# A change to a kernel

A Trainium2 kernel in raw Bass. Each change is traced through the code before it is run; then its result is given, and at the end why.

## The inputs

From the reference program:

~~~python
kernel_name = 'mk_seq_preln_d1_jaxref_r8_4bca52'
_drawn_inputs = setup_inputs
def setup_inputs(seed: int=0):
    np.random.seed(seed)
    _w = jnp.asarray
    def _L0_attn_setup():
        import jax, jax.numpy as jnp
        import numpy as np
        ROPE_BASE = 10000.0
        def _rope_tables(T, head_dim, dtype):
            inv_freq = 1.0 / ROPE_BASE ** (jnp.arange(0, head_dim, 2, dtype=jnp.float32) / head_dim)
            freqs = jnp.arange(T, dtype=jnp.float32)[:, None] * inv_freq[None, :]
            freqs = jnp.repeat(freqs, 2, axis=-1)
            return (jnp.cos(freqs).astype(dtype), jnp.sin(freqs).astype(dtype))
        def _rotate_half(x):
            x = x.reshape(x.shape[:-1] + (-1, 2))
            x1, x2 = (x[..., 0], x[..., 1])
            return jnp.stack((-x2, x1), axis=-1).reshape(x.shape[:-2] + (-1,))
        def _apply_rope(x, cos, sin):
            return x * cos[None, None] + _rotate_half(x) * sin[None, None]
        key = jax.random.key(seed)
        k1, k2, k3 = jax.random.split(key, 3)
        B, T, C = (4, 256, 128)
        x = jax.random.normal(k1, (B, T, C), dtype=jnp.float32)
        W_attn = jax.random.normal(k2, (C, 3 * C), dtype=jnp.float32) * 0.02
        W_proj = jax.random.normal(k3, (C, C), dtype=jnp.float32) * 0.02
        return {'x': x, 'W_attn': W_attn, 'W_proj': W_proj}
    _L0_attn_in = _L0_attn_setup()
    def _L0_ffn_setup():
        import jax, jax.numpy as jnp
        import numpy as np
        from jax.scipy.special import logsumexp
        EPS = 1e-06
        SINKHORN_ITERS = 8
        TEMPERATURE = 1.0
        def sinkhorn(logits):
            t = jnp.log(jnp.clip(logits, EPS)) / TEMPERATURE
            for _ in range(SINKHORN_ITERS):
                t = t - logsumexp(t, axis=-2, keepdims=True)
                t = t - logsumexp(t, axis=-1, keepdims=True)
            return jnp.exp(t)
        key = jax.random.key(seed)
        k1, k2, k3 = jax.random.split(key, 3)
        b, n, d, e, h = (4, 512, 128, 8, 1)
        x = jax.random.normal(k1, (b, n, d), dtype=jnp.float32)
        gate_w = jax.random.normal(k2, (h, d, e), dtype=jnp.float32)
        experts = jax.random.normal(k3, (e, d, d), dtype=jnp.float32) * 0.02
        return {'x': x, 'gate_w': gate_w, 'experts': experts}
    _L0_ffn_in = _L0_ffn_setup()
    _d = {'L0_attn_x': _L0_attn_in['x'], 'L0_attn_W_attn': _L0_attn_in['W_attn'], 'L0_attn_W_proj': _L0_attn_in['W_proj'], 'L0_ffn_gate_w': _L0_ffn_in['gate_w'], 'L0_ffn_experts': _L0_ffn_in['experts']}
    _x0 = _d['L0_attn_x']
    _d['L0_attn_x'] = jax.random.normal(jax.random.fold_in(jax.random.key(seed), 1), (8, 512, 128), dtype=_x0.dtype)
    del _x0
    return _d
def setup_inputs(seed=0):
    import zlib
    import numpy as np
    out = dict(_drawn_inputs(seed))
    spreads = {}
    factors = {'L0_attn_W_attn': 5.65, 'L0_attn_W_proj': 3.685}
    for name, (base, spread) in spreads.items():
        noise = np.random.default_rng([zlib.crc32(name.encode()), seed]).standard_normal(out[name].shape)
        drawn = base * np.exp(spread * noise) if base else spread * noise
        out[name] = jnp.asarray(drawn.astype(out[name].dtype))
    for name, factor in factors.items():
        out[name] = (out[name] * factor).astype(out[name].dtype)
    return out
~~~

## The kernel

This version passes the check below. Parts that the changes do not touch are left out, as marked.

~~~python
import numpy as np
import concourse.bass as bass
from concourse import mybir
from contextlib import ExitStack
F32 = mybir.dt.float32
F16 = mybir.dt.float16
BF16 = mybir.dt.bfloat16
U32 = mybir.dt.uint32
ACT = mybir.ActivationFunctionType
ALU = mybir.AluOpType
AX = mybir.AxisListType
B, T, C = 8, 512, 128
H, HD = 16, 8
E = 8
P = 128
TB = T // P
PAIRS = H // 2
TOPK = T // E
SINKHORN_ITERS = 8
MID = B * E - 2
LN_EPS = 1e-5
CLIP_EPS = 1e-6
Q_PART = [0, 0, 0, 1, 1, 2]
K_PART = [1, 0, 2, 0, 1, 0]
SLOTS = [[slice(0, 3), slice(3, 5), slice(5, 6)], [slice(1, 6, 2), slice(0, 5, 4), slice(2, 3)]]
PRODUCTS = len(Q_PART)
HEAD_ROWS = len(Q_PART) * HD
ROWS_K = 2 * HEAD_ROWS
MAX_ROW = ROWS_K
ALL_K = MAX_ROW + 4
VS = HD + 1
VKB = H * VS + 32
STEP = [("w", 8), ("n", 0), ("n", 1), ("v", 0), ("u", 0), ("w", 9), ("x", 0), ("u", 1), ("u", 2),
        ("v", 3), ("u", 3), ("mx", 0), ("v", 1), ("v", 2), ("u", 4), ("c", 0), ("x", 1), ("u", 5),
        ("c", 1), ("u", 6), ("c", 2), ("x", 2), ("u", 7), ("c", 3), ("c", 4), ("c", 5), ("x", 3),
        ("ot", 0), ("c", 6), ("u", 8), ("c", 7), ("u", 9), ("x", 4)]
LAST_V = [i for kind, i in STEP if kind == "v"][-1]
EXTRAS = {(0, 1): "xnT n", (0, 2): "q n", (0, 3): "qs n", (0, 4): "k n", (1, 0): "ks n",
          (1, 1): "yT p", (1, 2): "proj p", (1, 3): "v n", (2, 4): "xn2T p", (3, 2): "logits p"}
ROTATE = {(0, "c", 4): 0, (1, "u", 2): 1}
CUT = {(1, "x", 0): (0, 0), (1, "v", 1): (1, 0), (1, "c", 1): (1, 1), (1, "u", 6): (0, 1),
       (1, "x", 3): (1, 2)}
CUT_V = {(1, "c", 4): (0, 2)}
PART_ORDER = [(0, 0), (1, 0), (1, 1), (0, 1), (1, 2), (0, 2)]
SUBTRACT = {(1, "u", 2): (1, 0), (1, "u", 3): (0, 0), (1, "c", 1): (0, 1), (1, "u", 6): (1, 1)}
NORMALIZE = (0, "w", 9)
STATISTICS2 = (2, "w", 9)
RSTD2_AT = (2, "w", 9)
NORMALIZE2 = (2, "u", 6)
UNITS = [[(3, i, 0)] for i in range(4)] + [[(2, i, 0), (0, i, 3 * P)] for i in range(4)] + \
        [[(1, 2 * i, 0), (1, 2 * i + 1, 2 * P)] for i in range(2)]
NU = len(UNITS)
CHUNKS = [[(i, 0, 0)] for i in range(4)] + [[(i, 1, 0), (i, 3, 3 * P)] for i in range(4)] + \
         [[(2 * i, 2, 0), (2 * i + 1, 2, 2 * P)] for i in range(2)]
NC = len(CHUNKS)
AT = {(i, kb): (c, col) for c, parts in enumerate(CHUNKS) for i, kb, col in parts}
BANK = [0, 1, 2, 0, 1, 2, 0, 1, 2, 1]
BACK = [4, 2, 4, 3, 3, 3, 3, 3, 3, 2]
NZ = 8
ZEROED = {0: 2, 1: 6, 3: 6, 2: 8}
# ... lines 61 to 71 left out
MISC = _shared_bank_order()
MISC_START = ["xnT n"]
MISC_END = ["ot3 p", "yT p", "proj p", "xn2T p", "logits p"]
PREV = sum(m.endswith("p") for m in MISC)
NEXT = sum(m.endswith("n") for m in MISC)
DIRECT = 5
STORED = DIRECT * TB
SHARE = [[3], [3], [3], [2, 3], [2, 3]]
OTHERS = [[t for t in range(TB) if t not in own] for own in SHARE]
DENSE_END, DENSE_SINK = 3, SINKHORN_ITERS
def by_now(b):
    return sum(map(len, SHARE[:b + 1])), sum(map(len, OTHERS[:b + 1]))
class Batch:
    def __init__(self, b, par, prev=True, nxt=True, order=MISC):
        self.b, self.par, self.prev, self.nxt = b, par, prev, nxt
# ... lines 87 to 96 left out
    def extra(self, s, x):
        name, _, kind = EXTRAS.get((s, x), "").partition(" ")
        return name if (kind == "n" and self.nxt) or (kind == "p" and self.prev) else None
    def misc(self, name):
        return self.base + self.order.index(name)
def build(nc, x_in, w_qkv, w_swap, w_proj, gate_w, experts, rope, tri, ident, small, out):
    ctx = ExitStack()
    with ctx:
        def sb(name, shape, dt=F32):
            return ctx.enter_context(nc.sbuf_tensor(name, shape, dt))
        def sem(name):
            return ctx.enter_context(nc.semaphore(name))
        YS = sb("YS", [P, 22 * E * C])
        taken = [0]
        def arena(shape, dt=F32, keep=P):
            n = int(np.prod(shape[1:]))
            words = n if dt == F32 else n // 2
            v = YS[:, taken[0]:taken[0] + words]
            taken[0] += words
            v = v if dt == F32 else v.bitcast(dt)
            if len(shape) == 3:
                v = v.rearrange("p (a t) -> p a t", a=shape[1])
            return v
        KZ = [[arena([P, PAIRS, T], BF16) for h in range(2)] for i in range(2)]
        QP = [arena([P, PAIRS, T], BF16) for i in range(2)]
        PT = [arena([P, NC, T]) for i in range(2)]
        assert STORED * E * C <= taken[0] <= 22 * E * C
        WQKV = sb("WQKV", [P, 3 * C])
        WSWAP = sb("WSWAP", [P, 2 * C])
        WPROJ = sb("WPROJ", [P, C])
        WGATE = sb("WGATE", [P, E])
        WEXP = sb("WEXP", [P, E, C])
        ROPE = sb("ROPE", [P, 4, T])
        TRI = sb("TRI", [P, T])
        IDF = sb("IDF", [P, P])
        IDB = sb("IDB", [P, P], BF16)
        SMALL = sb("SMALL", [P, T + 2 * B * E - 2 + E])
        RANKC = sb("RANKC", [P, 2 * B * E - 2], BF16)
        ONES = sb("ONES", [P, P])
        NHALF = sb("NHALF", [P, B * TB])
        ONER = sb("ONER", [2, PAIRS * T], BF16)
        X = sb("X", [P, B * TB, C])
        LG = sb("LG", [P, B * TB, E])
        VP = [sb(f"VP{i}", [P, TB * VKB]) for i in range(2)]
        XN = sb("XN", [P, TB, C])
        XNT = sb("XNT", [P, T])
        ST = sb("ST", [P, B * TB, 6])
        MV = sb("MV", [P, B * TB, 2])
        RSTD = sb("RSTD", [P, B * TB])
        SHIFT = sb("SHIFT", [P, B * TB])
        TC = sb("TC", [P, T])
        TS = sb("TS", [P, T])
        RES = [sb(f"RES{w}", [P, T]) for w in range(2)]
        PARTS = [sb(f"PARTS{w}", [P, 3, T], BF16) for w in range(2)]
        MX = [sb(f"MX{i}", [P, 16]) for i in range(2)]
        NMX = sb("NMX", [P, 8, 2, 2], BF16)
        JUNK = [sb(f"JUNK{i}", [P, T], BF16) for i in range(3)]
        OT = sb("OT", [P, T])
        RSUM = sb("RSUM", [P, TB, 4])
        Y = sb("Y", [P, TB, C])
        YT = sb("YT", [P, T])
# ... lines 158 to 163 left out
        KT = sb("KT", [P, B, TB, E])
        PROD = sb("PROD", [P, 2, TB, B * E // 2])
        GATES = sb("GATES", [P, TB, B, E])
        SCALED = sb("SCALED", [P, B, TB, E])
        RINV = sb("RINV", [P, B * TB])
        RSC = sb("RSC", [P, B * TB])
        CSUM = sb("CSUM", [P, B, E])
        CSC = sb("CSC", [P, B, E])
        GT = [sb(f"GT{i}", [B * E, T]) for i in range(2)]
        TOPV = [sb(f"TOPV{i}", [B * E, 8]) for i in range(2)]
        TOPI = sb("TOPI", [B * E, TOPK], U32)
        TOPF = sb("TOPF", [B * E, 2, TOPK])
        IT = sb("IT", [P, B * E // 2])
        TOKEN = sb("TOKEN", [P, T], F16)
        OH = [sb(f"OH{i}", [P, T], BF16) for i in range(4)]
        RT = sb("RT", [B * E, T])
        KEY = sb("KEY", [P, TB * B, E])
        KMAX = sb("KMAX", [P, B * TB])
        HARD = sb("HARD", [P, B * TB, E])
        OPEN = sb("OPEN", [P, TB * B, E])
        W = sb("W", [P, TB * B * E])
        XS = [sb(f"XS{i}", [P, T]) for i in range(2)]
        WY = [YS[:, E * C * n:E * C * n + E * C].rearrange("p (e c) -> p e c", e=E)
# ... lines 187 to 190 left out
        CHB = ctx.enter_context(nc.psum_tensor("CHB", [P, 3 * T], F32))
        ROWB = ctx.enter_context(nc.psum_tensor("ROWB", [P, 3 * T], F32))
        CH = [CHB[:, T * i:T * i + T] for i in range(3)]
        ROWP = [ROWB[:, T * i:T * i + T] for i in range(3)]
        PVB = ctx.enter_context(nc.psum_tensor("PVB", [P, T], F32))
        MB = ctx.enter_context(nc.psum_tensor("MB", [P, T], F32))
        MBH = MB[:, :].bitcast(BF16)
        MB4 = MB[:, :].rearrange("p (a c) -> p a c", a=TB)
        SUMS = (MB, PVB)
        FIRSTB = ROWP + CH[0:2]
        EXPB = [CHB[:, 0:2 * T], ROWB[:, 0:2 * T]]
        DIRECTB = [(CH[0], CH[1]), (ROWP[0], ROWP[1]), (CH[2], PVB[:, :]), (ROWP[2], MB[:, :])]
        xn2_dram = nc.dram_tensor("xn2_scratch", [B, P, T], F32, kind="Internal").ap()
        scratch = nc.dram_tensor("parts_scratch", [2, 2, PRODUCTS, HD, 2, PAIRS, T], BF16, kind="Internal").ap()
# ... lines 205 to 209 left out
        later_weights = sem("later_weights_loaded")
        first_full = sem("first_projections")
        built = sem("constants_built")
        first_turned = sem("first_turned")
        one_rows = sem("one_rows_loaded")
        rows_ready = sem("score_rows_ready")
        row_max = sem("row_max_done")
        nmax_high = sem("minus_max_high")
        nmax_ready = sem("minus_max_ready")
        chunk_ready = sem("score_chunk_ready")
        exp_done = sem("exp_done")
        causal_done = sem("causal_done")
        pv_done = sem("pv_done")
        pv_copied = sem("pv_copied")
        misc_full = sem("misc_full")
        misc_free = sem("misc_free")
# ... lines 226 to 263 left out
        def batches(eng, one):
            one(Batch(0, 0, prev=False))
            with eng.Fori(1, B - 2, 2) as i:
                one(Batch(i, 1))
                one(Batch(i + 1, 0))
            one(Batch(B - 1, 1, nxt=False))
        def store_part(queue, b, par, w, n):
            queue.wait_ge(part[w], 3 * b + n + 1)
            dst = scratch[w, par][SLOTS[w][n]].rearrange("s d h a t -> (d h a) s t")
            queue.dma_start(dst, PARTS[w][:, n:n + 1, :].to_broadcast([P, dst.shape[1], T])).then_inc(stored[w], 16)
        def load_rows(queue, b, par, w):
            queue.wait_ge(stored[w], 48 * b + 48)
            for h in range(2):
                rows = (QP[par] if w == 0 else KZ[par][h])[:, :, :].rearrange("p a t -> p (a t)")
                queue.dma_start(rows[HEAD_ROWS * h:HEAD_ROWS * h + HEAD_ROWS, :],
                                scratch[w, par, :, :, h].rearrange("s d a t -> (s d) (a t)")).then_inc(loaded[w], 16)
        @block.sync
        def _(sp):
            xv = x_in.rearrange("b (t p) c -> b p t c", p=P)
            Xv = [X[:, TB * b:TB * b + TB, :] for b in range(B)]
            sp.dma_start(Xv[0], xv[0]).then_inc(x_first, 16)
            sp.dma_start(IDF[:, :], ident).then_inc(ident_loaded, 16)
            sp.dma_start(WQKV[:, :], w_qkv).then_inc(weights, 16)
            sp.dma_start(WSWAP[:, :], w_swap).then_inc(weights, 16)
            sp.dma_start(ROPE[:, :, :], rope).then_inc(weights, 16)
            sp.dma_start(TRI[:, :], tri).then_inc(tables, 16)
            sp.dma_start(SMALL[:, :], small).then_inc(tables, 16)
            sp.dma_start(WPROJ[:, :], w_proj).then_inc(later_weights, 16)
            sp.dma_start(WGATE[:, :], gate_w).then_inc(later_weights, 16)
            for b in range(1, B):
                sp.dma_start(Xv[b], xv[b]).then_inc(x_rest, 16)
            sp.dma_start(WEXP[:, :, :], experts.rearrange("e d o -> d e o")).then_inc(later_weights, 16)
            sp.wait_ge(built, 8)
            for i in range(2):
                for h in range(2):
                    r = MAX_ROW + 2 * h
                    sp.dma_start(KZ[i][h][r:r + 2, :, :].rearrange("p a t -> p (a t)"),
                                 ONER[:, :]).then_inc(one_rows, 16)
            for n in range(3):
                store_part(sp, 0, 0, 0, n)
            load_rows(sp, 0, 0, 0)
            def one(bt):
                if bt.nxt:
                    for w, n in PART_ORDER:
                        store_part(sp, bt.b + 1, 1 - bt.par, w, n)
                    if bt.prev:
                        sp.wait_ge(chunk_ready, 4 * NC * bt.b)
                    load_rows(sp, bt.b + 1, 1 - bt.par, 0)
                    load_rows(sp, bt.b + 1, 1 - bt.par, 1)
                if bt.prev:
                    save_xn2(bt)
            def save_xn2(bt):
                sp.wait_ge(misc_free, bt.misc("xn2T") + 1)
                sp.dma_start(xn2_dram[bass.ds(bt.b - 1, 1), :, :].rearrange("a p t -> p (a t)"),
                             XN2S[:, :]).then_inc(xn2_saved, 16)
            batches(sp, one)
            def load_xn2(b):
                sp.dma_start(XS[b % 2][:, :], xn2_dram[b]).then_inc(xs_ready[b % 2], 16)
            sp.wait_ge(xn2_saved, 16 * (B - 1))
            load_xn2(0)
            load_xn2(1)
            save_xn2(Batch(B, 0, order=MISC_END))
            for b in range(2, B):
                sp.wait_ge(y_full, TB * (b - 1))
                if b == B - 1:
                    sp.wait_ge(xn2_saved, 16 * B)
                load_xn2(b)
            for b in list(range(DIRECT, B)) + list(range(DIRECT)):
                if b >= DIRECT:
                    sp.wait_ge(chain, TB * E * (b - DIRECT + 1))
                else:
                    own, others = by_now(b)
                    own = min(own + own % 2, by_now(DIRECT - 1)[0])
                    sp.wait_ge(chain, TB * E * (B - DIRECT) + E * own)
                    sp.wait_ge(folded, 4 * others)
                sp.dma_start(out[b].rearrange("(t p) c -> p t c", p=P), X[:, TB * b:TB * b + TB, :]).then_inc(out_saved, 16)
            sp.wait_ge(out_saved, 16 * B)
        @block.tensor
        def _(pe):
            def misc(bt, name):
                n = bt.misc(name)
                if not isinstance(n, int) or n > 0:
                    pe.wait_ge(misc_free, n)
            def score_rows(b, par, s, u):
                n = 4 * NU * b + NU * s + u
                if s == 0 and u == 0:
                    pe.wait_ge(loaded[0], 32 * b + 32)
                    pe.wait_ge(loaded[1], 32 * b + 32)
                if not isinstance(b, int) or n >= BACK[u]:
                    pe.wait_ge(row_max, n + 1 - BACK[u])
                for qb, i, col in UNITS[u]:
                    pair, keys = 2 * s + i // 2, P * (qb + 1)
                    last = pe.matmul(ROWP[BANK[u]][:, col:col + keys], QP[par][0:ROWS_K, pair, P * qb:keys],
                                     KZ[par][i % 2][0:ROWS_K, pair, 0:keys], start=True, stop=True)
                last.then_inc(rows_ready, 1)
            def chunk(b, par, s, c, bt):
                n = 4 * NC * b + NC * s + c
                if c == 0:
                    pe.wait_ge(misc_free, bt.misc(f"mx{s}") + 1)
                if not isinstance(b, int) or n >= BACK[c]:
                    pe.wait_ge(exp_done, n + 1 - BACK[c])
                for i, kb, col in CHUNKS[c]:
                    pair, n = 2 * s + i // 2, T - P * kb
                    last = pe.matmul(CH[BANK[c]][:, col:col + n], KZ[par][i % 2][0:ALL_K, pair, P * kb:P * kb + P],
                                     QP[par][0:ALL_K, pair, P * kb:T], start=True, stop=True)
                last.then_inc(chunk_ready, 1)
            def values(b, par, s, kb):
                pe.wait_ge(causal_done, NZ * (4 * b + s) + ZEROED[kb])
                if kb == 0 and not (isinstance(b, int) and 4 * b + s == 0):
                    pe.wait_ge(pv_copied, 4 * b + s)
# ... lines 374 to 389 left out
            def max_rows(bt, b, s):
                misc(bt, f"mx{s}")
                pe.wait_ge(nmax_ready, 4 * b + s + 1)
                for j in range(2):
                    for qb in range(TB):
                        col = T * j + P * qb
                        last = pe.transpose(MBH[MAX_ROW:MAX_ROW + 4, col:col + P],
                                            NMX[:, 2 * qb + j, :, :].rearrange("p h n -> p (h n)"), IDB[:, :])
                last.then_inc(misc_full, 1)
            def xn_transposed(bt):
                misc(bt, "xnT")
                pe.wait_ge(xn_ready, bt.b + 2)
                transposes(lambda t: XN[:, t, :]).then_inc(misc_full, 1)
            def project(bt, name, weight):
                misc(bt, name)
                pe.matmul(MB[:, :], weight, XNT[:, :], start=True, stop=True).then_inc(misc_full, 1)
            def q(bt): project(bt, "q", WQKV[:, 0:C])
            def qs(bt): project(bt, "qs", WSWAP[:, 0:C])
            def k(bt): project(bt, "k", WQKV[:, C:2 * C])
            def ks(bt): project(bt, "ks", WSWAP[:, C:2 * C])
            def by_tiles(bt, name, src, weight, n):
                misc(bt, name)
# ... lines 412 to 415 left out
            def v(bt): by_tiles(bt, "v", XNT, WQKV[:, 2 * C:3 * C], C)
# ... lines 417 to 419 left out
            def proj(bt): by_tiles(bt, "proj", YT, WPROJ[:, :], C)
# ... lines 421 to 430 left out
            pe.wait_ge(weights, 48)
            pe.wait_ge(misc_free, 1)
            for w, bank in zip((WQKV[:, 0:C], WSWAP[:, 0:C], WQKV[:, C:2 * C], WSWAP[:, C:2 * C]), FIRSTB):
                pe.matmul(bank, w, XNT[:, :], start=True, stop=True).then_inc(first_full, 1)
            for t in range(TB):
                last = pe.matmul(FIRSTB[4][:, C * t:C * t + C], XNT[:, P * t:P * t + P], WQKV[:, 2 * C:3 * C],
                                 start=True, stop=True)
            last.then_inc(first_full, 1)
            pe.wait_ge(later_weights, 48)
            pe.wait_ge(built, 8)
            for u in range(NU):
                score_rows(0, 0, 0, u)
            pe.wait_ge(one_rows, 64)
            def one(bt):
                b, par = bt.b, bt.par
                for s in range(4):
                    nb, npar, ns = (b, par, s + 1) if s < 3 else (b + 1, 1 - par, 0)
                    vb, vpar, vs = (b, par, s - 1) if s > 0 else (b - 1, 1 - par, 3)
                    has_next, has_values = s < 3 or bt.nxt, s > 0 or bt.prev
                    for kind, i in STEP:
                        if kind == "u" and has_next:
                            score_rows(nb, npar, ns, i)
                        elif kind == "mx":
                            max_rows(bt, b, s)
                        elif kind == "c":
                            chunk(b, par, s, i, bt)
                        elif kind == "w" and has_values:
                            chunk(vb, vpar, vs, i, bt)
                        elif kind == "v" and has_values:
                            values(vb, vpar, vs, i)
                        elif kind == "ot" and has_values:
                            out_transposed(bt, vb, vs, f"ot{vs}")
                        elif kind == "x" and bt.extra(s, i):
                            extras[bt.extra(s, i)](bt)
# ... lines 465 to 530 left out
        def _(act):
            def take(bt, name, dst, src):
                act.wait_ge(misc_full, bt.misc(name) + 1)
                act.activation(dst, src, ACT.Copy).then_inc(misc_free, 1)
            def xn_taken(bt): take(bt, "xnT", XNT[:, :], MB[:, :])
# ... lines 536 to 539 left out
            def spread_v(dst, src):
                for t in range(TB):
                    last = act.activation(dst[:, t].rearrange("p (h d) -> p h d", d=VS)[:, :, 0:HD],
                                          src[:, t].rearrange("p (h d) -> p h d", d=HD), ACT.Copy)
                return last
# ... lines 545 to 550 left out
            def normalize_x2(b):
                act.wait_ge(ln2_rstd, b + 1)
                for t in range(TB):
                    last = act.activation(XN2[:, t, :], X[:, bass.ds(TB * b + t, 1), :].rearrange("p a c -> p (a c)"),
                                          ACT.Identity, scale=RSTD2[:, t:t + 1], bias=SHIFT2[:, t:t + 1])
                last.then_inc(xn2_ready, 1)
            def y_taken(bt): take(bt, "yT", YT[:, :], MB[:, :])
            def xn2_taken(bt):
                if not isinstance(bt.b, int) or bt.b > 1:
                    act.wait_ge(xn2_saved, 16 * bt.b - 16)
                take(bt, "xn2T", XN2S[:, :], MB[:, :])
            def cut(b, w, i):
                act.wait_ge(resid[w], 3 * b + i + 1)
                if i == 0 and not (isinstance(b, int) and b == 0):
                    act.wait_ge(stored[w], 48 * b)
                act.activation(PARTS[w][:, i, :], RES[w][:, :], ACT.Copy).then_inc(part[w], 1)
            def exps(b, s, c):
                act.wait_ge(chunk_ready, 4 * NC * b + NC * s + c + 1)
                if c == 0 and not (isinstance(b, int) and 4 * b + s < 2):
                    act.wait_ge(pv_done, 4 * b + s - 1)
                act.activation(PT[s % 2][:, c, :], CH[BANK[c]], ACT.Exp).then_inc(exp_done, 1)
            def max_rows_taken(bt, par, s):
                take(bt, f"mx{s}", QP[par][MAX_ROW:MAX_ROW + 4, 2 * s:2 * s + 2, :].rearrange("p a t -> p (a t)"),
                     MBH[MAX_ROW:MAX_ROW + 4, :])
            def values_taken(b, s):
                act.wait_ge(pv_done, 4 * b + s + 1)
                act.activation(OT[:, :], PVB[:, :], ACT.Copy).then_inc(pv_copied, 1)
            extras = {"xnT": xn_taken, "v": v_taken, "yT": y_taken, "xn2T": xn2_taken}
            start = Batch(-1, 1, order=MISC_START)
            xn_taken(start)
            act.wait_ge(built, 8)
            act.wait_ge(first_full, 5)
            spread_v(VP[0][:, :].rearrange("p (t v) -> p t v", t=TB)[:, :, 0:H * VS],
                     FIRSTB[4].rearrange("p (a c) -> p a c", a=TB))
# ... lines 585 to 587 left out
            def one(bt):
                for s in range(4):
                    vb, vs = (bt.b, s - 1) if s > 0 else (bt.b - 1, 3)
                    for kind, i in STEP:
                        if kind == "c":
                            exps(bt.b, s, i)
                        elif kind == "w" and (s > 0 or bt.prev):
                            exps(vb, vs, i)
                        elif kind == "mx":
                            max_rows_taken(bt, bt.par, s)
                        elif (kind, i) == ("v", LAST_V) and (s > 0 or bt.prev):
                            values_taken(vb, vs)
                        elif kind == "x" and bt.extra(s, i) in extras:
                            extras[bt.extra(s, i)](bt)
                        if bt.nxt and (s, kind, i) in CUT:
                            cut(bt.b + 1, *CUT[s, kind, i])
                        if bt.nxt and (s, kind, i) == NORMALIZE:
                            normalize_x(bt.b + 1)
                        if bt.prev and (s, kind, i) == NORMALIZE2:
                            normalize_x2(bt.b - 1)
            act.wait_ge(ln_rstd, 2)
            batches(act, one)
            end = Batch(B, 0, order=MISC_END)
            def copy_outputs(n):
                act.wait_ge(y_full, n + 1)
                act.activation(YS[:, E * C * n:E * C * n + E * C], EXPB[n % 2], ACT.Copy).then_inc(y_copied, 1)
            exps(B - 1, 3, 8)
            exps(B - 1, 3, 9)
            values_taken(B - 1, 3)
            y_taken(end)
            copy_outputs(0)
# ... lines 619 to 621 left out
            for n in range(2, STORED):
                copy_outputs(n)
            act.wait_ge(w_ready, 1)
            order = [(b, t) for b in range(DIRECT) for t in OTHERS[b]]
            for j, (b, t) in enumerate(order):
                if j >= 2:
                    act.wait_ge(folded, 4 * (j - 2) + 1)
                for e in range(E):
                    last = act.activation(WY[j % 2][:, e, :], outputs(TB * b + t, e), ACT.Copy, scale=weight(b, t, e))
                last.then_inc(weighted, 1)
        @block.gpsimd
        def _(pool):
            pool.memset(NHALF[:, :], -0.5)
            pool.memset(ONES[:, :], 1.0).then_inc(built, 1)
            def rstd(n, stats, mv, dst, shift, done):
                pool.wait_ge(stats, n)
                pool.nop(nofuse=True)
                pool.tensor_scalar(dst, mv[:, :, 1], LN_EPS, None, ALU.add)
                pool.tensor_scalar(shift, mv[:, :, 0], -1.0, None, ALU.mult)
                pool.drain()
                pool.tensor_tensor(dst, dst, NHALF[:, 0:dst.shape[1]], ALU.pow)
                pool.drain()
                pool.tensor_tensor(shift, shift, dst, ALU.mult).then_inc(done, 1)
            def rotate(bt, w):
                b = bt.b + 1
                pool.wait_ge(misc_free, bt.misc(("qs", "ks")[w]) + 1)
                if not (isinstance(b, int) and b == 0):
                    pool.wait_ge(part[w], 3 * b)
                pool.tensor_tensor(RES[w][:, :], TC[:, :], TS[:, :], ALU.add).then_inc(resid[w], 1)
            def subtract(b, w, i):
                pool.wait_ge(part[w], 3 * b + i + 1)
                pool.tensor_tensor(RES[w][:, :], RES[w][:, :], PARTS[w][:, i, :], ALU.subtract).then_inc(resid[w], 1)
            def causal(b, s, z):
                c = z + 2 if z >= 2 else 2 * z + 1
                pool.wait_ge(exp_done, 4 * NC * b + NC * s + c + 1)
                pool.nop(nofuse=True)
                if z < 2:
                    v = PT[s % 2][:, c - 1:c + 1, 0:P]
                else:
                    cols = [col // P for _, _, col in CHUNKS[c]]
                    v = PT[s % 2][:, c, :].rearrange("p (a t) -> p a t", a=TB)[:, 0:TB:cols[1] - cols[0], :]
                pool.affine_select(out=v, in_=v, pattern=[[0, 2], [1, P]], compare_op=ALU.is_ge, fill=0.0,
                                   base=0, channel_multiplier=-1).then_inc(causal_done, 1)
            rstd(1, ln_stats, MV[:, 0:TB], RSTD[:, 0:TB], SHIFT[:, 0:TB], ln_rstd)
            pool.memset(ONER[:, :], 1.0).then_inc(built, 1)
            for i in range(2):
                pool.memset(KZ[i][1][:, :, :].rearrange("p a t -> p (a t)").bitcast(U32), 0).then_inc(built, 1)
            rstd(2, ln_stats, MV[:, TB:], RSTD[:, TB:], SHIFT[:, TB:], ln_rstd)
            def one(bt):
                for s in range(4):
                    for kind, i in STEP:
                        vb, vs = (bt.b, s - 1) if s > 0 else (bt.b - 1, 3)
                        if kind == "c" and (i >= 4 or i % 2 == 1):
                            causal(bt.b, s, i - 2 if i >= 4 else i // 2)
                        if kind == "w" and (s > 0 or bt.prev):
                            causal(vb, vs, i - 2)
                        if bt.nxt and (s, kind, i) in ROTATE:
                            rotate(bt, ROTATE[s, kind, i])
                        if bt.nxt and (s, kind, i) in SUBTRACT:
                            subtract(bt.b + 1, *SUBTRACT[s, kind, i])
                        if bt.prev and (s, kind, i) == RSTD2_AT:
                            rstd(bt.b, ln2_stats, MV2, RSTD2[:, :], SHIFT2[:, :], ln2_rstd)
            batches(pool, one)
            causal(B - 1, 3, 6)
            causal(B - 1, 3, 7)
            rstd(B, ln2_stats, MV2, RSTD2[:, :], SHIFT2[:, :], ln2_rstd)
            order = [(b, t) for b in range(DIRECT) for t in OTHERS[b]]
            for j, (b, t) in enumerate(order):
                x = X[:, TB * b + t, :]
                pool.wait_ge(weighted, j + 1)
                pool.tensor_tensor(SUM4[:, :, :], WY[j % 2][:, 0:4, :], WY[j % 2][:, 4:8, :], ALU.add).then_inc(folded, 1)
                pool.wait_ge(folded, 4 * j + 1)
                pool.tensor_tensor(SUM2[:, :, :], SUM4[:, 0:2, :], SUM4[:, 2:4, :], ALU.add).then_inc(folded, 1)
                pool.wait_ge(folded, 4 * j + 2)
                pool.tensor_tensor(SUM1[:, :], SUM2[:, 0, :], SUM2[:, 1, :], ALU.add).then_inc(folded, 1)
                pool.wait_ge(folded, 4 * j + 3)
                pool.tensor_tensor(x, SUM1[:, :], x, ALU.add).then_inc(folded, 1)
        @block.vector
        def _(dve):
            dve.memset(KZ[0][0][:, :, :].rearrange("p a t -> p (a t)").bitcast(U32), 0).then_inc(built, 1)
            dve.memset(KZ[1][0][:, :, :].rearrange("p a t -> p (a t)").bitcast(U32), 0).then_inc(built, 1)
            def tile_of(b, t):
                return X[:, bass.ds(4 * b + t, 1), :].rearrange("p a c -> p (a c)")
            def statistics(tiles, st, mv, done):
                for t, x in enumerate(tiles):
                    dve.bn_stats(out=st[:, t, :], in_=x)
                dve.drain()
                for t in range(len(tiles)):
                    last = dve.bn_aggr(out=mv[:, t, :], in_=st[:, t, :])
                last.then_inc(done, 1)
# ... lines 712 to 716 left out
            def turn(bt, name, i, w, dst):
                b = bt.b + 1
                if i % 2 == 0:
                    if w == 1:
                        dve.wait_ge(resid[0], 3 * b + 1)
                    elif not (isinstance(b, int) and b == 0):
                        dve.wait_ge(resid[1], 3 * b - 2)
                dve.wait_ge(misc_full, bt.misc(name) + 1)
                dve.tensor_tensor(dst[:, :], MB[:, :], ROPE[:, i, :], ALU.mult).then_inc(misc_free, 1)
            def row_maxima(b, s, u):
                dve.wait_ge(rows_ready, 4 * NU * b + NU * s + u + 1)
                dve.nop(nofuse=True)
                for qb, i, col in UNITS[u]:
                    n = P * (qb + 1)
                    last = dve.tensor_tensor_reduce(out=JUNK[BANK[u]][:, col:col + n], in0=ROWP[BANK[u]][:, col:col + n],
                                                    in1=TRI[:, T - n:T], scale=1.0, scalar=-3e38,
                                                    op0=ALU.add, op1=ALU.max,
                                                    accum_out=MX[s % 2][:, 4 * qb + i:4 * qb + i + 1])
                last.then_inc(row_max, 1)
            def minus_max(b, s, half):
                mx = MX[s % 2][:, :].rearrange("p (a h) -> p a h", h=2)
                if half == 0:
                    dve.wait_ge(row_max, NU * (4 * b + s + 1))
                    dve.tensor_scalar(NMX[:, :, :, 0], mx, -1.0, None, ALU.mult).then_inc(nmax_high, 1)
                else:
                    dve.wait_ge(nmax_high, 4 * b + s + 1)
                    dve.scalar_tensor_tensor(out=NMX[:, :, :, 1], in0=mx, scalar=-1.0, in1=NMX[:, :, :, 0],
                                             op0=ALU.mult, op1=ALU.subtract).then_inc(nmax_ready, 1)
            def out_taken(bt, s):
                o = MB[:, :].rearrange("p (t i r) -> p t i r", t=TB, i=4)
                y = Y[:, :, 32 * s:32 * s + 32].rearrange("p t (i d) -> p t i d", i=4)
                dve.wait_ge(misc_full, bt.misc(f"ot{s}") + 1)
                dve.reciprocal(RSUM[:, :, :], o[:, :, :, HD])
                dve.drain()
                dve.tensor_tensor(y, o[:, :, :, 0:HD], RSUM[:, :, :].unsqueeze(3).to_broadcast([P, TB, 4, HD]),
                                  ALU.mult).then_inc(misc_free, 1)
            def add_attention(bt):
                dve.wait_ge(misc_full, bt.misc("proj") + 1)
                xt = X[:, bass.ds(4 * (bt.b - 1), TB), :].rearrange("p t c -> p (t c)")
                dve.tensor_tensor(xt, MB[:, :], xt, ALU.add).then_inc(misc_free, 1)
            def statistics2(bt):
                b = bt.b - 1
                dve.wait_ge(misc_free, bt.misc("proj") + 1)
                dve.nop(nofuse=True)
                statistics([tile_of(b, t) for t in range(TB)], ST2, MV2, ln2_stats)
            def clip_logits(bt):
                dve.wait_ge(misc_full, bt.misc("logits") + 1)
                dve.tensor_scalar(LG[:, bass.ds(4 * (bt.b - 1), TB), :].rearrange("p t e -> p (t e)"),
                                  MB[:, 0:TB * E], CLIP_EPS, None, ALU.max).then_inc(misc_free, 1)
# ... lines 766 to 818 left out
            def one(bt):
                b, par = bt.b, bt.par
                for s in range(4):
                    nb, npar, ns = (b, par, s + 1) if s < 3 else (b + 1, 1 - par, 0)
                    has_next, has_values = s < 3 or bt.nxt, s > 0 or bt.prev
                    for kind, i in STEP:
                        if kind == "u" and has_next:
                            row_maxima(nb, ns, i)
                        elif kind == "n":
                            minus_max(b, s, i)
                        elif kind == "ot" and has_values:
                            out_taken(bt, (s - 1) % 4)
                        elif kind == "x" and bt.extra(s, i) in extras:
                            extras[bt.extra(s, i)](bt)
                        if bt.nxt and (s, kind, i) in CUT_V:
                            cut(bt.b + 1, *CUT_V[s, kind, i])
                        if bt.prev and (s, kind, i) == STATISTICS2:
                            statistics2(bt)
# ... lines 837 to 905 left out
            ROUNDS = TOPK // 8
# ... lines 907 to 968 left out
_OUT = (B, T, C)
def _layout():
    d, half, pair = np.meshgrid(np.arange(HD), np.arange(2), np.arange(PAIRS), indexing="ij")
# ... lines 972 to 991 left out
def kernel(L0_attn_x, L0_attn_W_attn, L0_attn_W_proj, L0_ffn_gate_w, L0_ffn_experts):
# ... lines 993 to 1006 left out
    args = [nc.dram_tensor(f"in_{name}", a.shape, mybir.dt.from_np(a.dtype), kind="ExternalInput").ap()
            for name, a in arrays.items()]
    out = nc.dram_tensor("out_0", _OUT, F32, kind="ExternalOutput").ap()
# ... lines 1010 to 1013 left out
~~~

## The check

Each version is built for the chip and then run in the instruction-level simulator with its race detector on. The run must end, and the outputs must be finite and agree with the reference within bounds. A version can fail by a data race, a semaphore race, a deadlock, NaN or inf, wrong values, a read of memory that it has not written, or a refusal by the build. The simulator fills memory that was never written with NaN and refuses most reads of bytes that still belong to an earlier tile.

## Change 1, to the kernel above

~~~diff
--- before.py
+++ after.py
@@ -25,15 +25,15 @@
 SLOTS = [[slice(0, 3), slice(3, 5), slice(5, 6)], [slice(1, 6, 2), slice(0, 5, 4), slice(2, 3)]]
 PRODUCTS = len(Q_PART)
 HEAD_ROWS = len(Q_PART) * HD
-ROWS_K = 2 * HEAD_ROWS
-MAX_ROW = ROWS_K
-ALL_K = MAX_ROW + 4
+HALF = P // 2
+MAX_ROW = HEAD_ROWS
+ALL_K = MAX_ROW + 2
 VS = HD + 1
 VKB = H * VS + 32
-STEP = [("w", 8), ("n", 0), ("n", 1), ("v", 0), ("u", 0), ("w", 9), ("x", 0), ("u", 1), ("u", 2),
-        ("v", 3), ("u", 3), ("mx", 0), ("v", 1), ("v", 2), ("u", 4), ("c", 0), ("x", 1), ("u", 5),
-        ("c", 1), ("u", 6), ("c", 2), ("x", 2), ("u", 7), ("c", 3), ("c", 4), ("c", 5), ("x", 3),
-        ("ot", 0), ("c", 6), ("u", 8), ("c", 7), ("u", 9), ("x", 4)]
+STEP = [("n", 0), ("n", 1), ("w", 6), ("w", 7), ("mx", 0), ("u", 0), ("u", 1), ("v", 0), ("w", 8), ("w", 9),
+        ("x", 0), ("u", 2), ("u", 3), ("v", 3), ("x", 1), ("c", 0), ("c", 1), ("v", 1), ("u", 4), ("u", 5),
+        ("v", 2), ("c", 2), ("c", 3), ("x", 2), ("u", 6), ("u", 7), ("c", 4), ("c", 5), ("ot", 0), ("x", 3),
+        ("u", 8), ("u", 9), ("x", 4)]
 LAST_V = [i for kind, i in STEP if kind == "v"][-1]
 EXTRAS = {(0, 1): "xnT n", (0, 2): "q n", (0, 3): "qs n", (0, 4): "k n", (1, 0): "ks n",
           (1, 1): "yT p", (1, 2): "proj p", (1, 3): "v n", (2, 4): "xn2T p", (3, 2): "logits p"}
@@ -48,10 +48,10 @@
 RSTD2_AT = (2, "w", 9)
 NORMALIZE2 = (2, "u", 6)
 UNITS = [[(3, i, 0)] for i in range(4)] + [[(2, i, 0), (0, i, 3 * P)] for i in range(4)] + \
-        [[(1, 2 * i, 0), (1, 2 * i + 1, 2 * P)] for i in range(2)]
+        [[(1, i, 0), (1, i + 2, 2 * P)] for i in range(2)]
 NU = len(UNITS)
 CHUNKS = [[(i, 0, 0)] for i in range(4)] + [[(i, 1, 0), (i, 3, 3 * P)] for i in range(4)] + \
-         [[(2 * i, 2, 0), (2 * i + 1, 2, 2 * P)] for i in range(2)]
+         [[(i, 2, 0), (i + 2, 2, 2 * P)] for i in range(2)]
 NC = len(CHUNKS)
 AT = {(i, kb): (c, col) for c, parts in enumerate(CHUNKS) for i, kb, col in parts}
 BANK = [0, 1, 2, 0, 1, 2, 0, 1, 2, 1]
@@ -117,10 +117,10 @@
             if len(shape) == 3:
                 v = v.rearrange("p (a t) -> p a t", a=shape[1])
             return v
-        KZ = [[arena([P, PAIRS, T], BF16) for h in range(2)] for i in range(2)]
+        KP = [arena([P, PAIRS, T], BF16) for i in range(2)]
         QP = [arena([P, PAIRS, T], BF16) for i in range(2)]
         PT = [arena([P, NC, T]) for i in range(2)]
-        assert STORED * E * C <= taken[0] <= 22 * E * C
+        assert taken[0] <= 22 * E * C
         WQKV = sb("WQKV", [P, 3 * C])
         WSWAP = sb("WSWAP", [P, 2 * C])
         WPROJ = sb("WPROJ", [P, C])
@@ -149,7 +149,8 @@
         RES = [sb(f"RES{w}", [P, T]) for w in range(2)]
         PARTS = [sb(f"PARTS{w}", [P, 3, T], BF16) for w in range(2)]
         MX = [sb(f"MX{i}", [P, 16]) for i in range(2)]
-        NMX = sb("NMX", [P, 8, 2, 2], BF16)
+        NMX = sb("NMX", [P, TB * 2, 2, 2], BF16)
+        MXR = [sb(f"MXR{i}", [8, T], BF16) for i in range(2)]
         JUNK = [sb(f"JUNK{i}", [P, T], BF16) for i in range(3)]
         OT = sb("OT", [P, T])
         RSUM = sb("RSUM", [P, TB, 4])
@@ -210,12 +211,14 @@
         later_weights = sem("later_weights_loaded")
         first_full = sem("first_projections")
         built = sem("constants_built")
+        oner_built = sem("row_of_ones_built")
         first_turned = sem("first_turned")
         one_rows = sem("one_rows_loaded")
         rows_ready = sem("score_rows_ready")
         row_max = sem("row_max_done")
         nmax_high = sem("minus_max_high")
         nmax_ready = sem("minus_max_ready")
+        max_loaded = sem("max_rows_loaded")
         chunk_ready = sem("score_chunk_ready")
         exp_done = sem("exp_done")
         causal_done = sem("causal_done")
@@ -274,8 +277,8 @@
         def load_rows(queue, b, par, w):
             queue.wait_ge(stored[w], 48 * b + 48)
             for h in range(2):
-                rows = (QP[par] if w == 0 else KZ[par][h])[:, :, :].rearrange("p a t -> p (a t)")
-                queue.dma_start(rows[HEAD_ROWS * h:HEAD_ROWS * h + HEAD_ROWS, :],
+                rows = (QP, KP)[w][par][HALF * h:HALF * h + HEAD_ROWS, :, :]
+                queue.dma_start(rows.rearrange("p a t -> p (a t)"),
                                 scratch[w, par, :, :, h].rearrange("s d a t -> (s d) (a t)")).then_inc(loaded[w], 16)
         @block.sync
         def _(sp):
@@ -293,25 +296,36 @@
             for b in range(1, B):
                 sp.dma_start(Xv[b], xv[b]).then_inc(x_rest, 16)
             sp.dma_start(WEXP[:, :, :], experts.rearrange("e d o -> d e o")).then_inc(later_weights, 16)
-            sp.wait_ge(built, 8)
+            sp.wait_ge(oner_built, 1)
             for i in range(2):
                 for h in range(2):
-                    r = MAX_ROW + 2 * h
-                    sp.dma_start(KZ[i][h][r:r + 2, :, :].rearrange("p a t -> p (a t)"),
+                    r = HALF * h + MAX_ROW
+                    sp.dma_start(KP[i][r:r + 2, :, :].rearrange("p a t -> p (a t)"),
                                  ONER[:, :]).then_inc(one_rows, 16)
             for n in range(3):
                 store_part(sp, 0, 0, 0, n)
             load_rows(sp, 0, 0, 0)
+            def load_max(bt, s):
+                sp.wait_ge(misc_free, bt.misc(f"mx{s}") + 1)
+                for h in range(2):
+                    r = HALF * h + MAX_ROW
+                    sp.dma_start(QP[bt.par][r:r + 2, 2 * s:2 * s + 2, :],
+                                 MXR[s % 2][4 * h:4 * h + 4, :]).then_inc(max_loaded, 16)
             def one(bt):
+                load_max(bt, 0)
+                load_max(bt, 1)
                 if bt.nxt:
                     for w, n in PART_ORDER:
                         store_part(sp, bt.b + 1, 1 - bt.par, w, n)
+                load_max(bt, 2)
+                if bt.nxt:
                     if bt.prev:
                         sp.wait_ge(chunk_ready, 4 * NC * bt.b)
                     load_rows(sp, bt.b + 1, 1 - bt.par, 0)
                     load_rows(sp, bt.b + 1, 1 - bt.par, 1)
                 if bt.prev:
                     save_xn2(bt)
+                load_max(bt, 3)
             def save_xn2(bt):
                 sp.wait_ge(misc_free, bt.misc("xn2T") + 1)
                 sp.dma_start(xn2_dram[bass.ds(bt.b - 1, 1), :, :].rearrange("a p t -> p (a t)"),
@@ -351,21 +365,23 @@
                     pe.wait_ge(loaded[1], 32 * b + 32)
                 if not isinstance(b, int) or n >= BACK[u]:
                     pe.wait_ge(row_max, n + 1 - BACK[u])
+                    pe.nop(nofuse=True)
                 for qb, i, col in UNITS[u]:
-                    pair, keys = 2 * s + i // 2, P * (qb + 1)
-                    last = pe.matmul(ROWP[BANK[u]][:, col:col + keys], QP[par][0:ROWS_K, pair, P * qb:keys],
-                                     KZ[par][i % 2][0:ROWS_K, pair, 0:keys], start=True, stop=True)
+                    pair, keys, r = 2 * s + i // 2, P * (qb + 1), HALF * (i % 2)
+                    last = pe.matmul(ROWP[BANK[u]][:, col:col + keys], QP[par][r:r + HEAD_ROWS, pair, P * qb:keys],
+                                     KP[par][r:r + HEAD_ROWS, pair, 0:keys], start=True, stop=True)
                 last.then_inc(rows_ready, 1)
             def chunk(b, par, s, c, bt):
                 n = 4 * NC * b + NC * s + c
                 if c == 0:
-                    pe.wait_ge(misc_free, bt.misc(f"mx{s}") + 1)
+                    pe.wait_ge(max_loaded, 32 * (4 * b + s + 1))
                 if not isinstance(b, int) or n >= BACK[c]:
                     pe.wait_ge(exp_done, n + 1 - BACK[c])
+                    pe.nop(nofuse=True)
                 for i, kb, col in CHUNKS[c]:
-                    pair, n = 2 * s + i // 2, T - P * kb
-                    last = pe.matmul(CH[BANK[c]][:, col:col + n], KZ[par][i % 2][0:ALL_K, pair, P * kb:P * kb + P],
-                                     QP[par][0:ALL_K, pair, P * kb:T], start=True, stop=True)
+                    pair, n, r = 2 * s + i // 2, T - P * kb, HALF * (i % 2)
+                    last = pe.matmul(CH[BANK[c]][:, col:col + n], KP[par][r:r + ALL_K, pair, P * kb:P * kb + P],
+                                     QP[par][r:r + ALL_K, pair, P * kb:T], start=True, stop=True)
                 last.then_inc(chunk_ready, 1)
             def values(b, par, s, kb):
                 pe.wait_ge(causal_done, NZ * (4 * b + s) + ZEROED[kb])
@@ -390,11 +406,9 @@
             def max_rows(bt, b, s):
                 misc(bt, f"mx{s}")
                 pe.wait_ge(nmax_ready, 4 * b + s + 1)
-                for j in range(2):
-                    for qb in range(TB):
-                        col = T * j + P * qb
-                        last = pe.transpose(MBH[MAX_ROW:MAX_ROW + 4, col:col + P],
-                                            NMX[:, 2 * qb + j, :, :].rearrange("p h n -> p (h n)"), IDB[:, :])
+                for qb in range(TB):
+                    last = pe.transpose(MBH[0:8, P * qb:P * qb + P],
+                                        NMX[:, 2 * qb:2 * qb + 2, :, :].rearrange("p h n j -> p (h n j)"), IDB[:, :])
                 last.then_inc(misc_full, 1)
             def xn_transposed(bt):
                 misc(bt, "xnT")
@@ -437,7 +451,7 @@
                                  start=True, stop=True)
             last.then_inc(first_full, 1)
             pe.wait_ge(later_weights, 48)
-            pe.wait_ge(built, 8)
+            pe.wait_ge(built, 3)
             for u in range(NU):
                 score_rows(0, 0, 0, u)
             pe.wait_ge(one_rows, 64)
@@ -569,16 +583,17 @@
                 if c == 0 and not (isinstance(b, int) and 4 * b + s < 2):
                     act.wait_ge(pv_done, 4 * b + s - 1)
                 act.activation(PT[s % 2][:, c, :], CH[BANK[c]], ACT.Exp).then_inc(exp_done, 1)
-            def max_rows_taken(bt, par, s):
-                take(bt, f"mx{s}", QP[par][MAX_ROW:MAX_ROW + 4, 2 * s:2 * s + 2, :].rearrange("p a t -> p (a t)"),
-                     MBH[MAX_ROW:MAX_ROW + 4, :])
+            def max_rows_taken(bt, s):
+                if not isinstance(bt.b, int) or 4 * bt.b + s >= 2:
+                    act.wait_ge(max_loaded, 32 * (4 * bt.b + s - 1))
+                take(bt, f"mx{s}", MXR[s % 2][:, :], MBH[0:8, 0:T])
             def values_taken(b, s):
                 act.wait_ge(pv_done, 4 * b + s + 1)
                 act.activation(OT[:, :], PVB[:, :], ACT.Copy).then_inc(pv_copied, 1)
             extras = {"xnT": xn_taken, "v": v_taken, "yT": y_taken, "xn2T": xn2_taken}
             start = Batch(-1, 1, order=MISC_START)
             xn_taken(start)
-            act.wait_ge(built, 8)
+            act.wait_ge(built, 3)
             act.wait_ge(first_full, 5)
             spread_v(VP[0][:, :].rearrange("p (t v) -> p t v", t=TB)[:, :, 0:H * VS],
                      FIRSTB[4].rearrange("p (a c) -> p a c", a=TB))
@@ -594,7 +609,7 @@
                         elif kind == "w" and (s > 0 or bt.prev):
                             exps(vb, vs, i)
                         elif kind == "mx":
-                            max_rows_taken(bt, bt.par, s)
+                            max_rows_taken(bt, s)
                         elif (kind, i) == ("v", LAST_V) and (s > 0 or bt.prev):
                             values_taken(vb, vs)
                         elif kind == "x" and bt.extra(s, i) in extras:
@@ -611,8 +626,8 @@
             def copy_outputs(n):
                 act.wait_ge(y_full, n + 1)
                 act.activation(YS[:, E * C * n:E * C * n + E * C], EXPB[n % 2], ACT.Copy).then_inc(y_copied, 1)
-            exps(B - 1, 3, 8)
-            exps(B - 1, 3, 9)
+            for c in range(6, NC):
+                exps(B - 1, 3, c)
             values_taken(B - 1, 3)
             y_taken(end)
             copy_outputs(0)
@@ -663,9 +678,7 @@
                 pool.affine_select(out=v, in_=v, pattern=[[0, 2], [1, P]], compare_op=ALU.is_ge, fill=0.0,
                                    base=0, channel_multiplier=-1).then_inc(causal_done, 1)
             rstd(1, ln_stats, MV[:, 0:TB], RSTD[:, 0:TB], SHIFT[:, 0:TB], ln_rstd)
-            pool.memset(ONER[:, :], 1.0).then_inc(built, 1)
-            for i in range(2):
-                pool.memset(KZ[i][1][:, :, :].rearrange("p a t -> p (a t)").bitcast(U32), 0).then_inc(built, 1)
+            pool.memset(ONER[:, :], 1.0).then_inc(oner_built, 1)
             rstd(2, ln_stats, MV[:, TB:], RSTD[:, TB:], SHIFT[:, TB:], ln_rstd)
             def one(bt):
                 for s in range(4):
@@ -682,8 +695,8 @@
                         if bt.prev and (s, kind, i) == RSTD2_AT:
                             rstd(bt.b, ln2_stats, MV2, RSTD2[:, :], SHIFT2[:, :], ln2_rstd)
             batches(pool, one)
-            causal(B - 1, 3, 6)
-            causal(B - 1, 3, 7)
+            for z in range(4, NZ):
+                causal(B - 1, 3, z)
             rstd(B, ln2_stats, MV2, RSTD2[:, :], SHIFT2[:, :], ln2_rstd)
             order = [(b, t) for b in range(DIRECT) for t in OTHERS[b]]
             for j, (b, t) in enumerate(order):
@@ -698,8 +711,6 @@
                 pool.tensor_tensor(x, SUM1[:, :], x, ALU.add).then_inc(folded, 1)
         @block.vector
         def _(dve):
-            dve.memset(KZ[0][0][:, :, :].rearrange("p a t -> p (a t)").bitcast(U32), 0).then_inc(built, 1)
-            dve.memset(KZ[1][0][:, :, :].rearrange("p a t -> p (a t)").bitcast(U32), 0).then_inc(built, 1)
             def tile_of(b, t):
                 return X[:, bass.ds(4 * b + t, 1), :].rearrange("p a c -> p (a c)")
             def statistics(tiles, st, mv, done):
@@ -727,20 +738,20 @@
                 dve.wait_ge(rows_ready, 4 * NU * b + NU * s + u + 1)
                 dve.nop(nofuse=True)
                 for qb, i, col in UNITS[u]:
-                    n = P * (qb + 1)
+                    n, m = P * (qb + 1), 4 * qb + 2 * (i % 2) + i // 2
                     last = dve.tensor_tensor_reduce(out=JUNK[BANK[u]][:, col:col + n], in0=ROWP[BANK[u]][:, col:col + n],
                                                     in1=TRI[:, T - n:T], scale=1.0, scalar=-3e38,
                                                     op0=ALU.add, op1=ALU.max,
-                                                    accum_out=MX[s % 2][:, 4 * qb + i:4 * qb + i + 1])
+                                                    accum_out=MX[s % 2][:, m:m + 1])
                 last.then_inc(row_max, 1)
             def minus_max(b, s, half):
-                mx = MX[s % 2][:, :].rearrange("p (a h) -> p a h", h=2)
+                mx = MX[s % 2][:, :].rearrange("p (a j) -> p a j", j=2)
                 if half == 0:
                     dve.wait_ge(row_max, NU * (4 * b + s + 1))
-                    dve.tensor_scalar(NMX[:, :, :, 0], mx, -1.0, None, ALU.mult).then_inc(nmax_high, 1)
+                    dve.tensor_scalar(NMX[:, :, 0, :], mx, -1.0, None, ALU.mult).then_inc(nmax_high, 1)
                 else:
                     dve.wait_ge(nmax_high, 4 * b + s + 1)
-                    dve.scalar_tensor_tensor(out=NMX[:, :, :, 1], in0=mx, scalar=-1.0, in1=NMX[:, :, :, 0],
+                    dve.scalar_tensor_tensor(out=NMX[:, :, 1, :], in0=mx, scalar=-1.0, in1=NMX[:, :, 0, :],
                                              op0=ALU.mult, op1=ALU.subtract).then_inc(nmax_ready, 1)
             def out_taken(bt, s):
                 o = MB[:, :].rearrange("p (t i r) -> p t i r", t=TB, i=4)
~~~

### Trace

1. The hunks in order.
   - `STEP` is reordered. `ROWS_K` goes, `HALF = 64`, `MAX_ROW = 48`, `ALL_K = 50`.
   - `UNITS` and `CHUNKS`: the last two entries pair heads i and i+2.
   - `KZ` (four buffers) becomes `KP` (two); the lower assert on the arena goes.
   - `NMX` is re-laid; `MXR` [8, T] x2 is new.
   - Semaphores `oner_built` and `max_loaded` are new.
   - `load_rows` writes partitions 64h..64h+47. The rows of ones go to `KP`. `load_max` is added on SP.
   - PE: `score_rows` and `chunk` use row halves, with added nops and a `max_loaded` wait. `max_rows` makes four 8-row transposes.
   - `built` waits fall from 8 to 3. ACT `max_rows_taken` writes `MXR`. Tails run from 6 (exps) and 4 (causal). The key memsets go. DVE uses new `MX`/`NMX` indices.
   - The lines defining `ROTATE`, `CUT`, `CUT_V`, `PART_ORDER` and `SUBTRACT` lie between hunks and stay as they were.

2. Arena. `KP` 2 x 2048 words, `QP` 2 x 2048, `PT` 2 x 5120: 18432 of the 22528 words of `YS`. Stored outputs need 20480, still inside `YS`. `copy_outputs(2)` now lands on `KP[1]`, the last batch's keys. It follows `exps(B - 1, 3, c)` up to c = 9 on ACT, whose `chunk_ready` waits cover the last key reads. Closed.

3. Row halves. Operands start at partition 0 or 64 with 48 or 50 rows, so one 64-row half each. The Trainium skill's PSUM page says that writes from different row tiles into one bank and quadrant collide. Could one unit mix halves? `(1, i, 0), (1, i + 2, 2 * P)` have equal parity, as do the other pairs. Reuse across units: u=3 (bank 0) waits for `row_max` of u=0, u=9 (bank 1) for u=7, next u=1 for u=9. Closed by `BACK`.

4. Zero memsets removed. Are unwritten rows read? `score_rows` reads 48 rows, written by `load_rows`; `chunk` adds rows 48 and 49 of each half, written in `KP` by the `ONER` DMA (`one_rows` 64) and in `QP` by `load_max`. Rows 50..63 are not read. Closed.

5. `built`. Printed increments before were 1 + 1 + 2 + 2 = 6 against a wait of 8, so two come from omitted lines. Five of the printed ones go, leaving 1 + 2 = 3, which matches the new waits. `ONER` has its own semaphore.

6. Maxima layout. m = 4qb + 2(i%2) + i//2, so a = 2qb + parity and j = i//2. The transpose row is 4h + 2n + j. `MXR[4h:4h+4]` in row order is (n, j), and the destination `QP[r:r+2, 2s:2s+2, :]` is [2, 2, T] in the same order against a [4, T] source. The element counts agree at 2048. How the builder treats unequal dims is not printed and the verdict does not rest on it.

7. `max_loaded`. Two DMAs give 32 per set. PE waits for 32(4b+s+1). Set s+1's DMAs need `mx` of s+1, which PE issues after c0 of set s, so later increments cannot fill the count. `MXR[s % 2]` is rewritten after 32(4b+s-1), the load of set s-2. Closed.

8. New `STEP` against values: v0 needs `ZEROED` 2, met already by the earlier c1 and c3. v3 and v1 need 6, met by z=4, 5 at w6 and w7. v2 needs 8, met at w9. Each precedes its v in the list. Closed.

9. New `STEP` against the unchanged `CUT`. The new order runs x0, u2, u3, v3, x1, c0, c1, v1, u4, u5, v2, c2, c3, x2, u6, u7, c4, c5, ot0, x3. The old order had v1 well before c1. `CUT` has `(1, "v", 1): (1, 0)` and `(1, "c", 1): (1, 1)`. So does ACT now cut part 1 of the keys before part 0? In `one`, the step c1 with s = 1 calls `exps`, then `cut(bt.b + 1, 1, 1)`; only the next step, v1, calls `cut(bt.b + 1, 1, 0)`. Yes.

10. Does this stop it? Take batch 0, next batch b = 1. `act.wait_ge(resid[w], 3 * b + i + 1)` asks `resid[1] >= 5`. Each batch contributes three to `resid[1]`: one from `rotate`, two from `subtract`. The first batch's lines are partly left out, but `rotate` waiting for `part[w]` at 3b and `cut` at 3b + i + 1 fix that count at 3. Then `rotate(bt, 1)` at (1, u, 2) makes 4. The fifth comes from `subtract(1, 1, 0)`, which waits `part[1] >= 3*1 + 0 + 1 = 4`.

11. Who can raise `part[1]` to 4? The first batch left it at 3. `CUT_V` holds only `(0, 2)`, which is w = 0, on DVE. The remaining writer is `cut(1, 1, 0)` on ACT, queued behind the blocked wait. ACT waits for Pool's subtract, and Pool waits for ACT's later cut. Neither can move.

12. Could something else release `resid[1]`? `SUBTRACT` lists w = 1 only at (1, u, 2) and (1, u, 6), both on Pool in program order, the second behind the first. `rotate` for w = 1 runs once a batch. No.

13. The jam spreads. SP sits at `store_part` for (1, 0), waiting for `part[1] >= 4`, so `load_max(bt, 2)` never runs. PE and DVE stop once ACT's exps cease. If the PE's later waits are traced, `exp_done` for c2 onward in set 1 never arrives.

14. Remaining places. The `SUBTRACT` entries for w = 0 keep their relative order: part (0, 0) is cut at x0, subtracted at u3, then (0, 1) subtracted at c1 and cut at u6. The query side is sound. The `exps` tail from 6 and `causal` tail from 4 match w6..w9. The bank order in `_shared_bank_order` is left out and not needed.

15. Forecast: no earlier fault is established in the first batch's sets 0 and 1; the shape of `load_max` is an open minor risk at the build. The cycle between ACT's `cut(1, 1, 1)` and Pool's `subtract(1, 1, 0)` is certain on every schedule, since both are fixed program orders. A hang in batch 0 is expected.

Verdict before the run: it deadlocks (chance of passing: 3 in 100).

### Result

The version deadlocked.

~~~text
DeadlockException: Deadlock detected!
simulate(): machine quiescent with 10 timeline(s) still parked — deadlock:
  Core 0: ACT waits for PL, PL waits for ACT.
  The program has branches, so an instruction said to be still to come may never run.
  Core 0: ACT is stuck at I-2843 (Activation, kernel.py:580): k_residual (Sem130) is 4 and must be >= 5. PL I-3977 (TensorTensor, kernel.py:668) would add 1, but PL is stuck at it; 7 more instructions would add to it.
  Core 0: PL is stuck at I-3977 (TensorTensor, kernel.py:668): k_part (Sem132) is 3 and must be >= 4. ACT I-2843 (Activation, kernel.py:580) would add 1, but ACT is stuck at it; 8 more instructions would add to it.
  Core 0: SP is stuck at I-92 (DMACopy, kernel.py:276): k_part (Sem132) is 3 and must be >= 4. ACT I-2843 (Activation, kernel.py:580) would add 1, but ACT is stuck at it; 8 more instructions would add to it.
  Core 0: DVE is stuck at I-4914 (TensorCopy, kernel.py:727): q_residual (Sem129) is 4 and must be >= 6. PL I-3979 (TensorTensor, kernel.py:668) would add 1, but comes 1 instruction after I-3977, where PL is stuck; 7 more instructions would add to it.
  Core 0: PE is stuck at I-518 (EventSemaphore, just before kernel.p
~~~

## Trying a fix

Steps 9 to 11 found this: ACT at line 580 is `cut(1, 1, 1)`, with `k_residual` 4 of 5; Pool at line 668 is `subtract(1, 1, 0)`, with `k_part` 3 of 4. The reordered `STEP` needs the cut of part 0 keyed before c1 but not before u2.

~~~diff
--- before.py
+++ after.py
@@ -39,5 +39,5 @@
           (1, 1): "yT p", (1, 2): "proj p", (1, 3): "v n", (2, 4): "xn2T p", (3, 2): "logits p"}
 ROTATE = {(0, "c", 4): 0, (1, "u", 2): 1}
-CUT = {(1, "x", 0): (0, 0), (1, "v", 1): (1, 0), (1, "c", 1): (1, 1), (1, "u", 6): (0, 1),
+CUT = {(1, "x", 0): (0, 0), (1, "v", 3): (1, 0), (1, "c", 1): (1, 1), (1, "u", 6): (0, 1),
        (1, "x", 3): (1, 2)}
 CUT_V = {(1, "c", 4): (0, 2)}
~~~

With the key at v3, Pool rotates at u2, ACT cuts part 0 at v3, Pool subtracts, and ACT cuts part 1 at c1. The query cuts still alternate with their subtractions, and all counts stay the same. SP issues `load_max(bt, 1)` before these stores, so c0 is not held. The remaining risk is what the early hang hid: the left-out PE tail, the shared bank order and the new row layout. Chance of passing: 77 in 100.

The patched version passed the check.

The run confirms that moving one key of `CUT` cures the cycle; the patched version was not run on a chip. The reordered `STEP`, the row halves and every count stay. The cause's "but not before u2" is too strict: by the printed lines the key `(1, "w", 9)` would only make ACT wait, since by then ACT has run the exps of w9, and Pool's `rotate` and the steps in front of it need nothing later from ACT. The key `(1, "x", 0)` is not free: it already holds `(0, 0)`, and a second entry under it would drop that cut. At v3, ACT may wait for that `rotate` before the exps of c0. No other place needs mending.

## Why change 1 failed

Every engine runs its instructions in the order in which the code issues them, so a wait can be met only by an increment that does not stand behind it, directly or through another engine. Before the change the same tables were sound, because the old `STEP` put `("v", 1)` ahead of `("c", 1)`.

The deciding rule comes from the code's waits and each engine's in-order queue. The Trainium skill's PSUM page calls the ScalarE and GpSimd queues strict FIFO, and its hang guide names unsatisfiable semaphore waits as a cause, so a chip would hang too (not run).

The trace in hindsight. The forecast before the run was right, and steps 9 to 11 decided it.

Step 13 is false in one clause: "PE and DVE stop once ACT's exps cease". DVE stops in a cut of its own, waiting for q_residual at 3·1+2+1 = 6 while it is 4 (DVE's `cut` is among the left-out lines; the 6 of the message fits the formula printed for ACT's `cut`); the two increments it lacks are Pool's, `subtract(1, 0, 0)` and `subtract(1, 0, 1)`, both behind I-3977.

Step 10 took three `resid[1]` increments for the first batch partly from left-out lines, and the message's 4 agrees. Step 6's doubt about the shape of `load_max` is settled: the failing version was built, and the patched version, which keeps those lines, passed.

To carry over. When a schedule list is reordered, re-check every table keyed by its entries, also those that the diff does not touch. No wait may need an increment that stands behind it, in its own engine's order or through another engine's wait. For a chain of cut, subtract, cut this means that each engine meets its work on part i before its work on part i+1.
